# # A tenth table moved from row gathers to the one-hot fetch, with smaller one-hot and id buffers and four engines' schedules rearranged to match

A Trainium2 kernel in raw Bass, reviewed for correctness before it was run.

## The reference

~~~python
import numpy as np
import jax
import jax.numpy as jnp
def _softmax(x, axis=-1):
    return jax.nn.softmax(x, axis=axis)
def _gelu(x):
    return jax.nn.gelu(x, approximate=True)
def _silu(x):
    return jax.nn.silu(x)
def _sigmoid(x):
    return jax.nn.sigmoid(x)
def _layernorm(x, axis=-1, eps=1e-05):
    m = jnp.mean(x, axis=axis, keepdims=True)
    v = jnp.var(x, axis=axis, keepdims=True)
    return (x - m) / jnp.sqrt(v + eps)
def _scatter_add(tgt, idx, src, axis=0):
    return tgt.at[idx].add(src)
def _segment_sum(src, seg, n):
    return jax.ops.segment_sum(src, seg, n)
kernel_name = 'mk_dlrm_tower_d1_rec_r8_5e5980'
def setup_inputs(seed: int=0):
    np.random.seed(seed)
    _w = jnp.asarray
    def _rec_inputs():
        import jax
        import jax.numpy as jnp
        _tk = jax.random.key(seed)
        ids = jnp.stack([jax.random.randint(jax.random.fold_in(_tk, 200 + f), (2048,), 0, v, jnp.int32) for f, v in enumerate([1000, 1250, 12500, 125000, 1000, 1000, 12500, 1250, 1000, 12500, 12500, 12500, 1250, 1000, 12500, 1250, 12500, 1000, 12500, 1250, 1250, 1250, 1250, 1000, 1250, 1000])], axis=1)
        tbl_0 = 0.05 * jax.random.normal(jax.random.fold_in(_tk, 500 + 0), (1000, 128), jnp.float32)
        tbl_1 = 0.05 * jax.random.normal(jax.random.fold_in(_tk, 500 + 1), (1250, 128), jnp.float32)
        tbl_2 = 0.05 * jax.random.normal(jax.random.fold_in(_tk, 500 + 2), (12500, 128), jnp.float32)
        tbl_3 = 0.05 * jax.random.normal(jax.random.fold_in(_tk, 500 + 3), (125000, 128), jnp.float32)
        tbl_4 = 0.05 * jax.random.normal(jax.random.fold_in(_tk, 500 + 4), (1000, 128), jnp.float32)
        tbl_5 = 0.05 * jax.random.normal(jax.random.fold_in(_tk, 500 + 5), (1000, 128), jnp.float32)
        tbl_6 = 0.05 * jax.random.normal(jax.random.fold_in(_tk, 500 + 6), (12500, 128), jnp.float32)
        tbl_7 = 0.05 * jax.random.normal(jax.random.fold_in(_tk, 500 + 7), (1250, 128), jnp.float32)
        tbl_8 = 0.05 * jax.random.normal(jax.random.fold_in(_tk, 500 + 8), (1000, 128), jnp.float32)
        tbl_9 = 0.05 * jax.random.normal(jax.random.fold_in(_tk, 500 + 9), (12500, 128), jnp.float32)
        tbl_10 = 0.05 * jax.random.normal(jax.random.fold_in(_tk, 500 + 10), (12500, 128), jnp.float32)
        tbl_11 = 0.05 * jax.random.normal(jax.random.fold_in(_tk, 500 + 11), (12500, 128), jnp.float32)
        tbl_12 = 0.05 * jax.random.normal(jax.random.fold_in(_tk, 500 + 12), (1250, 128), jnp.float32)
        tbl_13 = 0.05 * jax.random.normal(jax.random.fold_in(_tk, 500 + 13), (1000, 128), jnp.float32)
        tbl_14 = 0.05 * jax.random.normal(jax.random.fold_in(_tk, 500 + 14), (12500, 128), jnp.float32)
        tbl_15 = 0.05 * jax.random.normal(jax.random.fold_in(_tk, 500 + 15), (1250, 128), jnp.float32)
        tbl_16 = 0.05 * jax.random.normal(jax.random.fold_in(_tk, 500 + 16), (12500, 128), jnp.float32)
        tbl_17 = 0.05 * jax.random.normal(jax.random.fold_in(_tk, 500 + 17), (1000, 128), jnp.float32)
        tbl_18 = 0.05 * jax.random.normal(jax.random.fold_in(_tk, 500 + 18), (12500, 128), jnp.float32)
        tbl_19 = 0.05 * jax.random.normal(jax.random.fold_in(_tk, 500 + 19), (1250, 128), jnp.float32)
        tbl_20 = 0.05 * jax.random.normal(jax.random.fold_in(_tk, 500 + 20), (1250, 128), jnp.float32)
        tbl_21 = 0.05 * jax.random.normal(jax.random.fold_in(_tk, 500 + 21), (1250, 128), jnp.float32)
        tbl_22 = 0.05 * jax.random.normal(jax.random.fold_in(_tk, 500 + 22), (1250, 128), jnp.float32)
        tbl_23 = 0.05 * jax.random.normal(jax.random.fold_in(_tk, 500 + 23), (1000, 128), jnp.float32)
        tbl_24 = 0.05 * jax.random.normal(jax.random.fold_in(_tk, 500 + 24), (1250, 128), jnp.float32)
        tbl_25 = 0.05 * jax.random.normal(jax.random.fold_in(_tk, 500 + 25), (1000, 128), jnp.float32)
        _rk = jax.random.fold_in(_tk, 7)
        r_dense_features = -0.000520686 + 1.00062 * jax.random.normal(jax.random.fold_in(_rk, 101), (2048, 128), jnp.float32)
        W_top1 = 0.0405887 * jax.random.normal(jax.random.fold_in(_tk, 801), (607, 512), jnp.float32)
        W_top2 = 0.0441942 * jax.random.normal(jax.random.fold_in(_tk, 802), (512, 256), jnp.float32)
        W_top3 = 0.0625 * jax.random.normal(jax.random.fold_in(_tk, 803), (256, 1), jnp.float32)
        b_top1 = jnp.zeros((512,), jnp.float32)
        b_top2 = jnp.zeros((256,), jnp.float32)
        return (r_dense_features, ids, tbl_0, tbl_1, tbl_2, tbl_3, tbl_4, tbl_5, tbl_6, tbl_7, tbl_8, tbl_9, tbl_10, tbl_11, tbl_12, tbl_13, tbl_14, tbl_15, tbl_16, tbl_17, tbl_18, tbl_19, tbl_20, tbl_21, tbl_22, tbl_23, tbl_24, tbl_25, W_top1, b_top1, W_top2, b_top2, W_top3)
    r_dense_features, ids, tbl_0, tbl_1, tbl_2, tbl_3, tbl_4, tbl_5, tbl_6, tbl_7, tbl_8, tbl_9, tbl_10, tbl_11, tbl_12, tbl_13, tbl_14, tbl_15, tbl_16, tbl_17, tbl_18, tbl_19, tbl_20, tbl_21, tbl_22, tbl_23, tbl_24, tbl_25, W_top1, b_top1, W_top2, b_top2, W_top3 = _rec_inputs()
    def _L0_rec_setup():
        import jax, jax.numpy as jnp
        import numpy as np
        F = 26
        N = F + 1
        _TRIU_I, _TRIU_J = np.triu_indices(N, k=1)
        key = jax.random.key(seed)
        k1, k2 = jax.random.split(key)
        B, D = (2048, 128)
        dense_features = jax.random.normal(k1, (B, D), dtype=jnp.float32)
        sparse_features = jax.random.normal(k2, (B, F, D), dtype=jnp.float32)
        return {'dense_features': dense_features, 'sparse_features': sparse_features}
    _L0_rec_all = _L0_rec_setup()
    _L0_rec_in = {k: v for k, v in _L0_rec_all.items() if k in ()}
    del _L0_rec_all
    return {'r_dense_features': r_dense_features, 'ids': ids, 'tbl_0': tbl_0, 'tbl_1': tbl_1, 'tbl_2': tbl_2, 'tbl_3': tbl_3, 'tbl_4': tbl_4, 'tbl_5': tbl_5, 'tbl_6': tbl_6, 'tbl_7': tbl_7, 'tbl_8': tbl_8, 'tbl_9': tbl_9, 'tbl_10': tbl_10, 'tbl_11': tbl_11, 'tbl_12': tbl_12, 'tbl_13': tbl_13, 'tbl_14': tbl_14, 'tbl_15': tbl_15, 'tbl_16': tbl_16, 'tbl_17': tbl_17, 'tbl_18': tbl_18, 'tbl_19': tbl_19, 'tbl_20': tbl_20, 'tbl_21': tbl_21, 'tbl_22': tbl_22, 'tbl_23': tbl_23, 'tbl_24': tbl_24, 'tbl_25': tbl_25, 'W_top1': W_top1, 'b_top1': b_top1, 'W_top2': W_top2, 'b_top2': b_top2, 'W_top3': W_top3}
def reference(r_dense_features, ids, tbl_0, tbl_1, tbl_2, tbl_3, tbl_4, tbl_5, tbl_6, tbl_7, tbl_8, tbl_9, tbl_10, tbl_11, tbl_12, tbl_13, tbl_14, tbl_15, tbl_16, tbl_17, tbl_18, tbl_19, tbl_20, tbl_21, tbl_22, tbl_23, tbl_24, tbl_25, W_top1, b_top1, W_top2, b_top2, W_top3):
    import jax
    import jax.numpy as jnp
    def _L0_rec_ref(dense_features, sparse_features):
        import jax, jax.numpy as jnp
        import numpy as np
        F = 26
        N = F + 1
        _TRIU_I, _TRIU_J = np.triu_indices(N, k=1)
        combined = jnp.concatenate([dense_features[:, None, :], sparse_features], axis=1)
        interactions = jnp.einsum('bnd,bmd->bnm', combined, combined)
        interactions_flat = interactions[:, _TRIU_I, _TRIU_J]
        return jnp.concatenate([dense_features, interactions_flat], axis=1)
    e = jnp.stack([tbl_0[ids[:, 0]], tbl_1[ids[:, 1]], tbl_2[ids[:, 2]], tbl_3[ids[:, 3]], tbl_4[ids[:, 4]], tbl_5[ids[:, 5]], tbl_6[ids[:, 6]], tbl_7[ids[:, 7]], tbl_8[ids[:, 8]], tbl_9[ids[:, 9]], tbl_10[ids[:, 10]], tbl_11[ids[:, 11]], tbl_12[ids[:, 12]], tbl_13[ids[:, 13]], tbl_14[ids[:, 14]], tbl_15[ids[:, 15]], tbl_16[ids[:, 16]], tbl_17[ids[:, 17]], tbl_18[ids[:, 18]], tbl_19[ids[:, 19]], tbl_20[ids[:, 20]], tbl_21[ids[:, 21]], tbl_22[ids[:, 22]], tbl_23[ids[:, 23]], tbl_24[ids[:, 24]], tbl_25[ids[:, 25]]], axis=1)
    z = _L0_rec_ref(r_dense_features, e)
    z = z.reshape(z.shape[0], -1)
    h = jnp.concatenate([z, r_dense_features], axis=1)
    h = jnp.maximum(h @ W_top1 + b_top1, 0.0)
    h = jnp.maximum(h @ W_top2 + b_top2, 0.0)
    y = h @ W_top3
    return y
_drawn_inputs = setup_inputs
def setup_inputs(seed=0):
    import zlib
    import numpy as np
    out = dict(_drawn_inputs(seed))
    spreads = {'b_top1': (0.0, 0.1), 'b_top2': (0.0, 0.1)}
    factors = {}
    for name, (base, spread) in spreads.items():
        noise = np.random.default_rng([zlib.crc32(name.encode()), seed]).standard_normal(out[name].shape)
        drawn = base * np.exp(spread * noise) if base else spread * noise
        out[name] = jnp.asarray(drawn.astype(out[name].dtype))
    for name, factor in factors.items():
        out[name] = (out[name] * factor).astype(out[name].dtype)
    return out
~~~

## The kernel before

This version deadlocked:

~~~text
DeadlockException: Deadlock detected!
simulate(): machine quiescent with 6 timeline(s) still parked — deadlock:
  core 0 I-1123: parked on SemWait { wait: SyncWait { sync_type: semaphore, id: 149, ant_name: Some("transposed"), wait_mode: sem_ge_reg, wait_value: None, wait_reg: Some("Pool_tmp_1120") }, receive_overhead_ns: 8 }
  core 0 I-3850: parked on SemWait { wait: SyncWait { sync_type: semaphore, id: 153, ant_name: Some("onehot_used"), wait_mode: sem_ge_reg, wait_value: None, wait_reg: Some("Activation_tmp_3847") }, receive_overhead_ns: 8 }
  core 0 I-3852: parked on DeviceAcquire { device: Engine { engine: Activation, component: WAIT_STAGE }, role: OTHER, parts: DeviceParts { mask: 65535, mode: 0 } }
  core 0 I-4698: parked on SemWait { wait: SyncWait { sync_type: semaphore, id: 104, ant_name: Some("ids_in0"), wait_mode: sem_ge_reg, wait_value: None, wait_reg: Some("DVE_tmp_4694") }, receive_overhead_ns: 11 }
  core 0 I-5150: parked on SemWait { wait: SyncWait { sync_type: semaphore, id: 164, ant_name: Some("y_kept"), wait_mode: sem_ge_reg, wait_value: None, wait_reg: Some("SP_tmp_231") }, receive_overhead_ns: 0 }
  core 0 I-5186: parked on SemWait { wait: SyncWait { sync_type: semaphore, id: 152, ant_name: Some("compared"), wait_mode: sem_ge_reg, wait_value: None, wait_reg: Some("PE_tmp_2574") }, receive_overhead_ns: 12 }
  Core 0: DVE waits for SP, SP waits for DVE.
  The program has branches, so an instruction said to be still to come may never run.
[cut]
~~~

~~~python
from contextlib import ExitStack
import concourse.bass as bass
from concourse import mybir
P = 128
ALU = mybir.AluOpType
ACT = mybir.ActivationFunctionType
F32 = mybir.dt.float32
I32 = mybir.dt.int32
U32 = mybir.dt.uint32
F32R = mybir.dt.float32r
VECTORS = 27
SPREAD = (1, 5, 6, 9, 14, 18, 24, 26, 2)
ORDER = [f for f in range(VECTORS) if f not in SPREAD] + list(SPREAD)
def dlrm_tower(nc, dense, ids, ids_by_item, tables, w1, w1_laid, b1, w2, b2, w3, out):
    B, D = dense.shape
    F = len(tables)
    N = F + 1
    H1, H2 = w1.shape[1], w2.shape[1]
    M1, M2 = H1 // P, H2 // P
    PAIRS = N * (N - 1) // 2
    R = 2 * P
    ROUNDS = B // R
    assert D == P and B % (2 * R) == 0 and w1.shape[0] == 2 * D + PAIRS and N == VECTORS
    PASSES = ROUNDS // 2
    Q = 4
    UNITS = 2
    QS = P // (UNITS * Q)
    COLS = 15
    JG = -(-COLS // Q)
    count = [min(JG, COLS - g * JG) for g in range(Q)]
    SECOND = 14
    merged = [(max(1, g * JG), min(12, g * JG + JG - 1) - max(1, g * JG) + 1) for g in range(Q)]
    PER_UNIT = Q * Q
    NA = ND = UNITS * PER_UNIT
    U = UNITS * 2
    NP = 32
    PAIR = 2 * N
    SLOT = 64
    assert QS * SLOT == 2 * 512 and PAIR <= SLOT
    NR = N - len(SPREAD)
    groups = [list(range(a, min(a + 4, NR))) for a in range(0, NR, 4)]
    NG = len(groups)
    X = len(SPREAD)
    V = tables[SPREAD[0] - 1].shape[0]
    KP = 125
    KH = 4
    KT = [tables[f - 1].shape[0] // KP for f in SPREAD]
    T0 = [sum(KT[:n]) for n in range(X + 1)]
    LONG, SHORT = max(KT), min(KT)
    assert all(tables[f - 1].shape[0] == KP * KT[n] for n, f in enumerate(SPREAD))
    PARTS = [{8: ((0, 4), (4, 4)), 10: ((0, 3), (3, 3), (6, 2), (8, 2))}[kt] for kt in KT]
    H0 = [sum(len(p) for p in PARTS[:n]) for n in range(X + 1)]
    H = H0[X]
    RING = 4
    NB = 3
    assert X == 9 and NG == 5 and H % RING == 0 and X % NB == 0
    with ExitStack() as ctx:
        def sb(name, shape, dt=F32):
            return ctx.enter_context(nc.sbuf_tensor(name, shape, dt))
        def ps(name, shape):
            return ctx.enter_context(nc.psum_tensor(name, shape, F32))
        def sem(name):
            return ctx.enter_context(nc.semaphore(name))
        ident = sb("ident", [P, P])
        idx_sb = sb("idx_sb", [P, 4, NR - 1], I32)
        idx = [idx_sb[:, v] for v in range(4)]
        rows = [sb(f"rows{u}", [P, NR, D]) for u in range(2)]
        vecs = [sb(f"vecs{s}", [P, 2, P, NP]) for s in range(2)]
        inter = sb("inter", [P, JG, P])
        x_hi = sb("x_hi", [P, JG + 1, R], F32R)
        x_lo = sb("x_lo", [P, JG + 1, R], F32R)
        w_hi = sb("w_hi", [P, JG + 1, H1], F32R)
        w_lo = sb("w_lo", [P, JG + 1, H1], F32R)
        w2_sb = sb("w2_sb", [P, M1, H2])
        small = sb("small", [P, M1 + 2 * M2])
        b1_sb, b2_sb, w3_sb = small[:, 0:M1], small[:, M1:M1 + M2], small[:, M1 + M2:]
        h1_sb = sb("h1_sb", [P, M1, R])
        h2_sb = h1_sb[:, 0:M2, :]
        w_dense1 = rows[1][:, NR - 8:NR - 4, :].rearrange("p s d -> p (s d)")
        w_dense2 = rows[1][:, NR - 4:NR, :].rearrange("p s d -> p (s d)")
        assert H1 == 4 * D
        ids_sb = sb("ids_sb", [P, NB, R], I32)
        y_wide = sb("y_wide", [P, 2 * R])
        y_sb = y_wide[0:1].rearrange("p (r n) -> p r n", r=2)
        unread = y_wide[64:P]
        row_of_i = [inter[:, n, 0:kt].bitcast(I32) for n, kt in enumerate((LONG, SHORT))]
        mask_i = inter[:, 2, 0:JG].bitcast(I32)
        mask_f = inter[:, 3, 0:JG]
        t_hi = sb("t_hi", [P, T0[X], D], F32R)
        t_lo = sb("t_lo", [P, T0[X], D], F32R)
        mask = sb("mask", [P, JG], I32)
        onehot = [sb(f"onehot{n}", [P, KH, R], F32R) for n in range(RING)]
        W_PIECES = ((0, 2), (4, 5), (2, 4))
        FIRST_W, DENSE_W, LAST_W = range(X, X + 3)
        PIECES = [0, 1, 2, 3, 4, 5, DENSE_W, *range(6, X), FIRST_W, LAST_W]
        N_PIECES = X + len(W_PIECES)
        SIZE = SHORT * D
        assert 8 * SIZE <= 2 * P * NP and SIZE == 2 * H1 == M1 * R and sorted(PIECES) == list(range(N_PIECES))
        def split_count(n):
            return PIECES.index(n) + 1
        def piece(n, hi):
            if n < X:
                return (t_hi if hi else t_lo)[0:KP, T0[n]:T0[n + 1]].rearrange("p t d -> p (t d)")
            a, b = W_PIECES[n - X]
            return (w_hi if hi else w_lo)[:, a:b, :].rearrange("p j n -> p (j n)")
        def staged_piece(n):
            if n < X:
                at = (n if n < 8 else (n - 8) * 2) * SIZE
                return vecs[1][:].rearrange("p t b n -> p (t b n)")[0:KP, at:at + KT[n] * D]
            if n == DENSE_W:
                return w_dense1
            return h1_sb[:].rearrange("p m r -> p (m r)")
        vec_ps = [ps(f"vec_ps{k}", [P, 512]) for k in range(2)]
        dots_ps = ps("dots_ps", [P, QS, SLOT])
        row_ps = ps("row_ps", [P, 512])
        row_of = {LONG: row_ps[:, 0:LONG], SHORT: row_ps[:, LONG:LONG + SHORT]}
        fetch_ps = ps("fetch_ps", [P, 512])[:, 0:R]
        mlp_ps = [ps(f"mlp_ps{m}", [P, 512])[:, 0:R] for m in range(2)]
        ident_set = sem("ident_set")
        ident_made = sem("ident_made")
        rows_counted = sem("rows_counted")
        rows_cast = sem("rows_cast")
        ids_in = [sem(f"ids_in{n}") for n in range(NB)]
        mask_begun = sem("mask_begun")
        mask_steps = sem("mask_steps")
        staged = [sem(f"staged{n}") for n in range(N_PIECES)]
        hi_made = sem("hi_made")
        lo_made = sem("lo_made")
        pads_zero = sem("pads_zero")
        dense_w_in = sem("dense_w_in")
        mlp_w_in = sem("mlp_w_in")
        dense_w_sum = sem("dense_w_sum")
        x_hi_made = sem("x_hi_made")
        x_lo_made = sem("x_lo_made")
        idx_in = [sem(f"idx_in{v}") for v in range(4)]
        dense_in = [sem(f"dense_in{u}") for u in range(2)]
        gathered = [[sem(f"gathered{u}_{k}") for k in range(NG)] for u in range(2)]
        tiles_begun = sem("tiles_begun")
        weights_left = sem("weights_left")
        pauses_begun = sem("pauses_begun")
        pauses_made = sem("pauses_made")
        transposed = sem("transposed")
        vecs_by_act = sem("vecs_by_act")
        vecs_by_dve = sem("vecs_by_dve")
        compared = sem("compared")
        onehot_used = sem("onehot_used")
        fetched = sem("fetched")
        dots_done = sem("dots_done")
        inter_by_act = sem("inter_by_act")
        inter_by_dve = sem("inter_by_dve")
        quadrants_begun = sem("quadrants_begun")
        h1_done = sem("h1_done")
        relu1_done = sem("relu1_done")
        h2_done = sem("h2_done")
        relu2_done = sem("relu2_done")
        y_done = sem("y_done")
        y_kept = sem("y_kept")
        y_free = sem("y_free")
        out_written = sem("out_written")
        def groups_of(tiles):
            return (tiles + 2) * NG
        def static(i):
            return isinstance(i, int)
        def items_made(i, r, k=0):
            return i * (2 * X) + (r + 1) * X + k
        def halves_made(i, r, k=0):
            return i * (2 * H) + (r + 1) * H + H0[k]
        def part_buffer(k, h):
            return onehot[(H0[k] + h) % RING]
        def ids_count(i, r, k):
            return i * (2 * (X // NB) * 16) + ((r + 1) * (X // NB) + k // NB + 1) * 16
        def passes(eng, step, last_step):
            step((0, 0), None)
            with eng.Fori(0, PASSES - 1) as i:
                step((i, 1), (i, 0))
                step((i + 1, 0), (i, 1))
            last_step(PASSES - 1)
        block = ctx.enter_context(nc.Block())
        @block.sync
        def _(sp):
            def load_idx(i, v):
                sp.dma_start(idx[v][:], ids[bass.ds(i * (4 * P) + v * P, P), :]).then_inc(idx_in[v], 16)
            def load_dense(i, v):
                u = v % 2
                sp.dma_start(rows[u][:, 0, :], dense[bass.ds(i * (4 * P) + v * P, P), :]).then_inc(dense_in[u], 16)
            def load_table(n):
                src = tables[SPREAD[n] - 1].rearrange("(p t) d -> p (t d)", t=KT[n])
                for a, b in ((0, 112), (112, KP)):
                    sp.dma_start(staged_piece(n)[a:b], src[a:b]).then_inc(staged[n], 16)
            def load_ids(i, r, k):
                r, k = r + k // X, k % X
                if not (static(i) and i == 0 and r == -1 and k < NB):
                    done = halves_made(i, r) + H0[k - NB + 1] if k >= NB else halves_made(i, r) - H + H0[X + k - NB + 1]
                    sp.wait_ge(compared, done)
                sp.dma_start(ids_sb[0:KP, k % NB, :],
                             ids_by_item[k:k + 1, bass.ds((i * 2 + r + 1) * R, R)].to_broadcast([KP, R])).then_inc(
                    ids_in[k % NB], 16)
            load_idx(0, 0)
            for k in range(NB):
                load_ids(0, -1, k)
            for n in range(8):
                load_table(n)
                if n < 2:
                    load_dense(0, n)
                    load_idx(0, n + 1)
            load_idx(0, 3)
            sp.dma_start(staged_piece(DENSE_W), w1_laid[:, 4 * H1:5 * H1]).then_inc(staged[DENSE_W], 16)
            sp.dma_start(w_dense2, w1[D + PAIRS:2 * D + PAIRS, :]).then_inc(dense_w_in, 16)
            sp.dma_start(staged_piece(FIRST_W), w1_laid[:, 0:2 * H1]).then_inc(staged[FIRST_W], 16)
            for k in range(NB, X + NB):
                load_ids(0, -1, k)
                for n in range(8, X):
                    if k == n - 3:
                        sp.wait_ge(lo_made, split_count((n - 8) * 2 + 1))
                        load_table(n)
            with nc.allow_non_contiguous_dma(reason="a few hundred numbers, once"):
                sp.dma_start(b1_sb, b1.rearrange("(m p) -> p m", p=P)).then_inc(mlp_w_in, 16)
                sp.dma_start(b2_sb, b2.rearrange("(m p) -> p m", p=P)).then_inc(mlp_w_in, 16)
                sp.dma_start(w3_sb, w3.rearrange("(m p) o -> p (m o)", p=P)).then_inc(mlp_w_in, 16)
            sp.dma_start(w2_sb[:], w2.rearrange("(m p) n -> p m n", p=P)).then_inc(mlp_w_in, 16)
            sp.wait_ge(lo_made, split_count(FIRST_W))
            sp.dma_start(staged_piece(LAST_W), w1_laid[:, 2 * H1:4 * H1]).then_inc(staged[LAST_W], 16)
            def refill(i, v):
                sp.wait_ge(transposed, i * (4 * NG) + groups_of(v + 1))
                load_dense(*((i, v + 2) if v < 2 else (i + 1, v - 2)))
                load_idx(i + 1, v)
            def write_y(i, r):
                sp.wait_ge(y_kept, i * 2 + r + 1)
                sp.dma_start(out[bass.ds((i * 2 + r) * R, R), :].rearrange("t o -> o t"), y_sb[:, r, :]).then_inc(
                    out_written, 16)
            def step(now, prev):
                i, r = now
                for k in range(NB, X + NB):
                    load_ids(i, r, k)
                    if k == 4:
                        refill(i, r * 2)
                    if k == 6:
                        refill(i, r * 2 + 1)
                    if k == 8 and prev:
                        write_y(*prev)
            def last_step(i):
                write_y(i, 0)
                write_y(i, 1)
            sp.sem_inc(out_written, 32)
            passes(sp, step, last_step)
            sp.wait_ge(out_written, 32 + 16 * ROUNDS)
        @block.gpsimd
        def _(pool):
            PAUSES = NR - 1
            def pause(i, v, n):
                if static(i) and i == 0 and v == 0 and n == 0:
                    pool.wait_ge(ident_made, 1)
                else:
                    pool.wait_ge(pauses_made, i * (4 * PAUSES) + v * PAUSES + n)
                pool.sem_inc(pauses_begun, 1)
                pool.memset(unread, 0.0).then_inc(pauses_made, 1)
            def gather_tile(i, v, first):
                pool.wait_ge(idx_in[v], i * 16 + 16)
                pool.wait_ge(transposed, i * (4 * NG) + groups_of(v - 1))
                pool.sem_inc(tiles_begun, 1)
                for k, group in enumerate(groups):
                    for s in group:
                        if s == NR - 8 and first and v == 1:
                            pool.wait_ge(lo_made, split_count(DENSE_W))
                            pool.sem_inc(weights_left, 1)
                        if ORDER[s]:
                            f = ORDER[s]
                            nc.gpsimd.indirect_dma_start(
                                out=rows[v % 2][:, s, :], out_offset=None, in_=tables[f - 1][:, :],
                                in_offset=bass.IndirectOffsetOnAxis(ap=idx[v][:, s - 1:s].bitcast(U32), axis=0),
                            ).then_inc(gathered[v % 2][k], 16)
                            pause(i, v, s - 1)
            for n, kt in enumerate((LONG, SHORT)):
                pool.iota(row_of_i[n], pattern=[[1, kt]], base=0, channel_multiplier=kt).then_inc(rows_counted, 1)
            pool.iota(mask_i, pattern=[[-1, JG]], base=0, channel_multiplier=1).then_inc(mask_begun, 1)
            pool.memset(ident[:], 1.0).then_inc(ident_set, 1)
            pool.wait_ge(ident_set, 1)
            pool.affine_select(out=ident[:], in_=ident[:], compare_op=ALU.is_equal, fill=0.0, base=0,
                               pattern=[[-1, P]], channel_multiplier=1).then_inc(ident_made, 1)
            for v in range(4):
                gather_tile(0, v, True)
            with pool.Fori(0, PASSES - 1) as i:
                for v in range(4):
                    gather_tile(i + 1, v, False)
        @block.tensor
        def _(pe):
            def transpose_rows(i, v, ks):
                u = v % 2
                for k in ks:
                    group = groups[k]
                    kk = v * NG + k
                    n_gathers = len([s for s in group if ORDER[s]])
                    pe.wait_ge(gathered[u][k], i * (32 * n_gathers) + (v // 2 + 1) * 16 * n_gathers)
                    if k == 0:
                        pe.wait_ge(dense_in[u], i * 32 + (v // 2 + 1) * 16)
                    freed = vecs_by_dve if kk % 2 else vecs_by_act
                    pe.wait_ge(freed, i * (2 * NG) + kk // 2 + 1)
                    for n, s in enumerate(group):
                        last = pe.transpose(vec_ps[kk % 2][:, n * P:(n + 1) * P], rows[u][:, s, :], ident[:])
                    last.then_inc(transposed, 1)
            def dots(i, v, u):
                vs = vecs[v // 2][:, v % 2]
                first = static(i) and i == 0 and v == 0
                if u == 0:
                    end = (v + 1) * NG
                    pe.wait_ge(vecs_by_act, i * (2 * NG) + (end + 1) // 2 + 1)
                    pe.wait_ge(vecs_by_dve, i * (2 * NG) + end // 2 + 1)
                    if v % 2 == 0:
                        pe.wait_ge(fetched, items_made(i, v // 2))
                    if first:
                        pe.wait_ge(pads_zero, 2)
                if not (first and u == 0):
                    pe.wait_ge(inter_by_act, i * (4 * NA) + v * NA + u * PER_UNIT)
                    pe.wait_ge(inter_by_dve, i * (4 * ND) + v * ND + u * PER_UNIT)
                for h in range(2):
                    for n in range(QS):
                        b = u * UNITS * 2 * QS + h * 2 * QS + n * 2
                        last = pe.matmul(dots_ps[h * 64:h * 64 + 64, n, 0:PAIR],
                                         vs[:, b:b + 2, :].rearrange("p b f -> p (b f)"), vs[:, b:b + 2, 0:N],
                                         start=True, stop=True)
                    last.then_inc(dots_done, 1)
            def fetch(i, r, k):
                items, before = items_made(i, r, k), halves_made(i, r, k)
                for h, (a, n) in enumerate(PARTS[k]):
                    pe.wait_ge(compared, before + h + 1)
                    if h == 0 and not (static(items) and items == 0):
                        pe.wait_ge(fetched, items)
                    for t in range(a, a + n):
                        for part in (t_hi, t_lo):
                            last = pe.matmul(fetch_ps, part[0:KP, T0[k] + t, :], part_buffer(k, h)[0:KP, t - a, :],
                                             start=(t == 0 and part is t_hi),
                                             stop=(t == KT[k] - 1 and part is t_lo))
                    last.then_inc(onehot_used, 1)
            def layer1(i, r, *ms):
                parts = i * 8 + (r + 1) * 4
                for m in ms:
                    if m == 0:
                        pe.wait_ge(lo_made, N_PIECES)
                        pe.wait_ge(x_hi_made, parts)
                        if not (static(i) and i == 0 and r == 0):
                            pe.wait_ge(y_kept, i * 2 + r)
                    elif m >= 2:
                        pe.wait_ge(relu1_done, i * (2 * M1) + r * M1 + m - 1)
                    for at in range(3 * (JG + 1)):
                        if at < 2 * (JG + 1):
                            jj, w, x = at // 2, (w_hi, w_lo)[at % 2], x_hi
                        else:
                            jj, w, x = at - 2 * (JG + 1), w_hi, x_lo
                            if m == 0 and jj == 0:
                                pe.wait_ge(x_lo_made, parts)
                        last = pe.matmul(mlp_ps[m % 2], w[:, jj, m * P:(m + 1) * P], x[:, jj, :],
                                         start=(at == 0), stop=(at == 3 * (JG + 1) - 1))
                    last.then_inc(h1_done, 1)
            def layer2(i, r, m):
                if m == 0:
                    pe.wait_ge(mlp_w_in, 64)
                    pe.wait_ge(relu1_done, i * (2 * M1) + (r + 1) * M1)
                for k in range(M1):
                    last = pe.matmul(mlp_ps[m], w2_sb[:, k, m * P:(m + 1) * P], h1_sb[:, k, :],
                                     start=(k == 0), stop=(k == M1 - 1))
                last.then_inc(h2_done, 1)
            def layer3(i, r):
                pe.wait_ge(relu2_done, i * (2 * M2) + (r + 1) * M2)
                for k in range(M2):
                    last = pe.matmul(mlp_ps[0][0:1], w3_sb[:, k:k + 1], h2_sb[:, k, :],
                                     start=(k == 0), stop=(k == M2 - 1))
                last.then_inc(y_done, 1)
            pe.sem_inc(transposed, groups_of(0))
            def step(now, prev):
                i, r = now
                v = r * 2
                if prev:
                    transpose_rows(i, v, (0, 1))
                    fetch(i, r, 0)
                    transpose_rows(i, v, (2, 3, 4))
                    layer1(*prev, 0)
                else:
                    for k in range(X):
                        pe.wait_ge(lo_made, split_count(k))
                        fetch(0, -1, k)
                        if k == 4:
                            pe.wait_ge(ident_made, 1)
                        if 4 <= k < 9:
                            transpose_rows(i, v, (k - 4,))
                    fetch(i, r, 0)
                dots(i, v, 0)
                fetch(i, r, 1)
                if prev:
                    layer1(*prev, 1)
                    layer1(*prev, 2)
                else:
                    transpose_rows(i, v + 1, (0, 1))
                fetch(i, r, 2)
                dots(i, v, 1)
                if prev:
                    transpose_rows(i, v + 1, (0, 1))
                if prev:
                    layer1(*prev, 3)
                transpose_rows(i, v + 1, (2, 3, 4))
                fetch(i, r, 3)
                dots(i, v + 1, 0)
                fetch(i, r, 4)
                if prev:
                    layer2(*prev, 0)
                fetch(i, r, 5)
                dots(i, v + 1, 1)
                fetch(i, r, 6)
                if prev:
                    layer2(*prev, 1)
                fetch(i, r, 7)
                fetch(i, r, 8)
                if prev:
                    layer3(*prev)
            def last_step(i):
                transpose_rows(i, 2, range(NG))
                layer1(i, 0, 0)
                dots(i, 2, 0)
                layer1(i, 0, 1, 2)
                dots(i, 2, 1)
                transpose_rows(i, 3, (0, 1))
                layer1(i, 0, 3)
                transpose_rows(i, 3, (2,))
                layer2(i, 0, 0)
                layer2(i, 0, 1)
                transpose_rows(i, 3, (3, 4))
                dots(i, 3, 0)
                layer3(i, 0)
                dots(i, 3, 1)
                layer1(i, 1, *range(M1))
                layer2(i, 1, 0)
                layer2(i, 1, 1)
                layer3(i, 1)
            passes(pe, step, last_step)
        def copy_vecs(eng, copy, i, v, k, done):
            kk = v * NG + k
            a, n = groups[k][0], len(groups[k])
            eng.wait_ge(transposed, i * (4 * NG) + groups_of(0) + kk + 1)
            copy(vecs[v // 2][:, v % 2, :, a:a + n],
                 vec_ps[kk % 2][:, 0:n * P].rearrange("p (f b) -> p b f", f=n)).then_inc(done, 1)
        def products_of(q, a, n):
            o = q % 2 * N
            return dots_ps[q * 32:q * 32 + N, :, o + a:o + a + n].rearrange("p s j -> p j s")
        def inter_of(u, q, g, a, n):
            return inter[g * 32:g * 32 + N, a:a + n, u * (Q * QS) + q * QS:u * (Q * QS) + (q + 1) * QS]
        def in_turn(x):
            return x.rearrange("p (h s two) -> p h two s", two=2, s=QS)
        @block.scalar
        def _(act):
            def copy_fetched(i, r, *ks):
                for k in ks:
                    act.wait_ge(onehot_used, halves_made(i, r, k) + len(PARTS[k]))
                    nc.scalar.copy(vecs[(r + 1) % 2][:, :, :, NR + k],
                                   fetch_ps.rearrange("p (t b) -> p t b", t=2)).then_inc(fetched, 1)
            act.sem_inc(vecs_by_act, 1)
            def split(n):
                act.wait_ge(staged[n], 32 if n < X else 16)
                if n == DENSE_W:
                    act.wait_ge(dense_w_sum, 1)
                nc.scalar.copy(piece(n, True), staged_piece(n)).then_inc(hi_made, 1)
            def take_vectors(i, v, *ks):
                for k in ks:
                    assert (v * NG + k) % 2 == 0
                    copy_vecs(act, nc.scalar.copy, i, v, k, vecs_by_act)
            def take_products(i, v, u):
                if u == 0 and not (static(i) and i == 0 and v == 0):
                    act.wait_ge(x_lo_made, i * 8 + v * 2)
                for q in range(Q):
                    act.wait_ge(dots_done, i * (8 * UNITS) + v * 2 * UNITS + u * 2 + q // 2 + 1)
                    for g in range(Q):
                        nc.scalar.copy(inter_of(u, q, g, 0, count[g]),
                                       products_of(q, g * JG, count[g])).then_inc(inter_by_act, 1)
            def split_input(i, v):
                mine = slice((v % 2) * P, (v % 2 + 1) * P)
                nc.scalar.copy(x_hi[:, JG, mine].rearrange("p (h two s) -> p h two s", two=2, s=QS),
                               in_turn(vecs[v // 2][:, v % 2, :, 0])).then_inc(x_hi_made, 1)
                act.wait_ge(inter_by_act, i * (4 * NA) + (v + 1) * NA)
                act.wait_ge(inter_by_dve, i * (4 * ND) + (v + 1) * ND)
                nc.scalar.copy(x_hi[:, 0:JG, mine], inter[:]).then_inc(x_hi_made, 1)
            def rectify1(i, r, *ms):
                for m in ms:
                    if m == 0:
                        act.wait_ge(mlp_w_in, 64)
                    act.wait_ge(h1_done, i * (2 * M1) + r * M1 + m + 1)
                    nc.scalar.activation(h1_sb[:, m, :], mlp_ps[m % 2], ACT.Relu,
                                         bias=b1_sb[:, m:m + 1]).then_inc(relu1_done, 1)
            def rectify2(i, r, *ms):
                for m in ms:
                    act.wait_ge(h2_done, i * (2 * M2) + r * M2 + M2)
                    nc.scalar.activation(h2_sb[:, m, :], mlp_ps[m], ACT.Relu,
                                         bias=b2_sb[:, m:m + 1]).then_inc(relu2_done, 1)
            def step(now, prev):
                i, r = now
                v = r * 2
                if prev:
                    take_vectors(i, v, 0)
                    copy_fetched(i, r, 0)
                    take_vectors(i, v, 2, 4)
                    rectify1(*prev, 0)
                else:
                    for n in range(2):
                        split(n)
                    for n in range(X):
                        copy_fetched(0, -1, n)
                        if n + 2 < X:
                            if n + 2 == 6:
                                split(DENSE_W)
                            split(n + 2)
                        if n in (4, 6, 8):
                            take_vectors(i, v, n - 4)
                    split(FIRST_W)
                    copy_fetched(i, r, 0)
                    act.wait_ge(pads_zero, 1)
                take_products(i, v, 0)
                copy_fetched(i, r, 1)
                if prev:
                    rectify1(*prev, 1, 2)
                else:
                    take_vectors(i, v + 1, 1)
                copy_fetched(i, r, 2)
                take_products(i, v, 1)
                if prev:
                    take_vectors(i, v + 1, 1)
                else:
                    split(LAST_W)
                if prev:
                    rectify1(*prev, 3)
                split_input(i, v)
                take_vectors(i, v + 1, 3)
                copy_fetched(i, r, 3)
                take_products(i, v + 1, 0)
                copy_fetched(i, r, 4, 5)
                take_products(i, v + 1, 1)
                copy_fetched(i, r, 6)
                if prev:
                    rectify2(*prev, 0, 1)
                split_input(i, v + 1)
                copy_fetched(i, r, 7, 8)
            def last_step(i):
                take_vectors(i, 2, 0, 2, 4)
                rectify1(i, 0, 0)
                take_products(i, 2, 0)
                rectify1(i, 0, 1, 2)
                take_products(i, 2, 1)
                take_vectors(i, 3, 1)
                rectify1(i, 0, 3)
                split_input(i, 2)
                rectify2(i, 0, 0, 1)
                take_vectors(i, 3, 3)
                take_products(i, 3, 0)
                take_products(i, 3, 1)
                split_input(i, 3)
                rectify1(i, 1, *range(M1))
                rectify2(i, 1, 0, 1)
            passes(act, step, last_step)
        @block.vector
        def _(dve):
            def compare(i, r, k, first=0, last=None):
                r, k = r + k // X, k % X
                before = halves_made(i, r, k)
                for h, (a, n) in list(enumerate(PARTS[k]))[first:last]:
                    if h == 0:
                        dve.wait_ge(ids_in[k % NB], ids_count(i, r, k))
                    if not (static(before) and before + h < RING):
                        dve.wait_ge(onehot_used, before + h - RING + 1)
                    dve.tensor_tensor(
                        part_buffer(k, h)[0:KP, 0:n],
                        ids_sb[0:KP, k % NB, :].rearrange("p (o r) -> p o r", o=1).to_broadcast([KP, n, R]),
                        row_of[KT[k]][0:KP, a:a + n].rearrange("p (t o) -> p t o", o=1).to_broadcast([KP, n, R]),
                        ALU.is_equal).then_inc(compared, 1)
            dve.sem_inc(vecs_by_dve, 1)
            dve.wait_ge(rows_counted, 2)
            for n, kt in enumerate((LONG, SHORT)):
                dve.tensor_copy(row_of[kt], row_of_i[n]).then_inc(rows_cast, 1)
            dve.wait_ge(rows_cast, 2)
            def split(n):
                dve.wait_ge(hi_made, split_count(n))
                dve.tensor_tensor(piece(n, False), staged_piece(n), piece(n, True).bitcast(F32),
                                  ALU.subtract).then_inc(lo_made, 1)
            def make_mask():
                dve.wait_ge(mask_begun, 1)
                dve.tensor_copy(mask_f, mask_i).then_inc(mask_steps, 1)
                dve.wait_ge(mask_steps, 1)
                for g in range(Q):
                    mine = slice(g * 32, (g + 1) * 32)
                    dve.tensor_scalar(mask_f[mine], mask_f[mine], -float(g * (32 + JG) + SECOND // 2), None,
                                      ALU.add).then_inc(mask_steps, 1)
                dve.wait_ge(mask_steps, Q + 1)
                dve.tensor_tensor(mask_f, mask_f, mask_f, ALU.mult).then_inc(mask_steps, 1)
                dve.wait_ge(mask_steps, Q + 2)
                dve.tensor_scalar(mask[:], mask_f, 40.0, None, ALU.is_gt).then_inc(mask_steps, 1)
                dve.wait_ge(mask_steps, Q + 3)
                dve.memset(inter[:], 0.0).then_inc(pads_zero, 1)
                dve.memset(vecs[0][:, :, :, N:], 0.0).then_inc(pads_zero, 1)
            def sum_dense_weights():
                dve.wait_ge(dense_w_in, 16)
                dve.wait_ge(staged[DENSE_W], 16)
                dense_part = staged_piece(DENSE_W)
                dve.tensor_tensor(dense_part, dense_part, w_dense2, ALU.add).then_inc(dense_w_sum, 1)
            def take_vectors(i, v, *ks):
                for k in ks:
                    assert (v * NG + k) % 2 == 1
                    copy_vecs(dve, dve.tensor_copy, i, v, k, vecs_by_dve)
            def merge_products(i, v, u):
                for q in range(Q):
                    dve.wait_ge(inter_by_act, i * (4 * NA) + v * NA + u * PER_UNIT + (q + 1) * Q)
                    dve.sem_inc(quadrants_begun, 1)
                    for g, (c, n) in enumerate(merged):
                        a = c - g * JG
                        dve.copy_predicated(
                            inter_of(u, q, g, a, n),
                            mask[g * 32:g * 32 + N, a:a + n].rearrange("p (j s) -> p j s", s=1).to_broadcast([N, n, QS]),
                            products_of(q, c + SECOND, n)).then_inc(inter_by_dve, 1)
            def split_input(i, v):
                mine = slice((v % 2) * P, (v % 2 + 1) * P)
                dve.wait_ge(x_hi_made, i * 8 + v * 2 + 1)
                turned = [x[:, JG, mine].rearrange("p (h two s) -> p h two s", two=2, s=QS) for x in (x_hi, x_lo)]
                dve.tensor_tensor(turned[1], in_turn(vecs[v // 2][:, v % 2, :, 0]), turned[0].bitcast(F32),
                                  ALU.subtract).then_inc(x_lo_made, 1)
                dve.wait_ge(x_hi_made, i * 8 + v * 2 + 2)
                dve.tensor_tensor(x_lo[:, 0:JG, mine], inter[:], x_hi[:, 0:JG, mine].bitcast(F32),
                                  ALU.subtract).then_inc(x_lo_made, 1)
            def keep_y(i, r):
                dve.wait_ge(y_done, i * 2 + r + 1)
                dve.wait_ge(out_written, i * 32 + r * 16 + 16)
                dve.sem_inc(y_free, 1)
                dve.tensor_copy(in_turn(y_sb[:, r, :]),
                                mlp_ps[0][0:1].rearrange("p (h two s) -> p h two s", two=2, s=QS)).then_inc(y_kept, 1)
            def step(now, prev):
                i, r = now
                v = r * 2
                if prev:
                    take_vectors(i, v, 1, 3)
                    compare(i, r, 1)
                    compare(i, r, 2)
                else:
                    compare(0, -1, 0)
                    make_mask()
                    for k in range(X):
                        if k == 5:
                            sum_dense_weights()
                        if k == 6:
                            split(DENSE_W)
                        split(k)
                        compare(0, -1, k, 2)
                        if k + 1 < X:
                            compare(0, -1, k + 1, 0, 2)
                        if k in (6, 8):
                            take_vectors(i, v, k - 5)
                    dve.wait_ge(lo_made, split_count(X - 1))
                    dve.memset(vecs[1][:, :, :, N:], 0.0)
                    compare(i, r, 0)
                    compare(i, r, 1)
                    compare(i, r, 2)
                    split(FIRST_W)
                merge_products(i, v, 0)
                if not prev:
                    take_vectors(i, v + 1, 0)
                compare(i, r, 3)
                merge_products(i, v, 1)
                if prev:
                    take_vectors(i, v + 1, 0)
                else:
                    split(LAST_W)
                take_vectors(i, v + 1, 2)
                split_input(i, v)
                take_vectors(i, v + 1, 4)
                compare(i, r, 4)
                compare(i, r, 5)
                merge_products(i, v + 1, 0)
                compare(i, r, 6)
                compare(i, r, 7)
                merge_products(i, v + 1, 1)
                compare(i, r, 8)
                split_input(i, v + 1)
                compare(i, r, 9)
                if prev:
                    keep_y(*prev)
            def last_step(i):
                take_vectors(i, 2, 1, 3)
                merge_products(i, 2, 0)
                merge_products(i, 2, 1)
                take_vectors(i, 3, 0, 2)
                split_input(i, 2)
                take_vectors(i, 3, 4)
                merge_products(i, 3, 0)
                keep_y(i, 0)
                merge_products(i, 3, 1)
                split_input(i, 3)
                keep_y(i, 1)
            passes(dve, step, last_step)
TABLES = [f"tbl_{f}" for f in range(26)]
INPUTS = ["r_dense_features", "ids", *TABLES, "W_top1", "b_top1", "W_top2", "b_top2", "W_top3"]
def columns_of_pairs():
    pairs = {}
    for c in range(15):
        for i in range(VECTORS):
            if 0 < (i - c) % VECTORS <= 13:
                pairs[i, c] = c
            elif 1 <= c <= 12 and i != c + 14:
                pairs[i, c] = c + 14
    assert len({frozenset(p) for p in ((i, j) for (i, _), j in pairs.items())}) == len(pairs) == 351
    return pairs
def lay_out_w1(w1):
    import numpy as np
    n, d = VECTORS, 128
    laid = np.zeros((128, 5, w1.shape[1]), w1.dtype)
    for (i, c), j in columns_of_pairs().items():
        g, jj = divmod(c, 4)
        a, b = sorted((ORDER[i], ORDER[j]))
        laid[32 * g + i, jj] = w1[d + a * n - a * (a + 1) // 2 + b - a - 1]
    laid[:, 4] = w1[:d]
    return laid.reshape(128, -1)
def kernel(**inputs):
    import numpy as np
    import concourse.bacc as bacc
    from concourse.bass_utils import run_bass_kernel_spmd
    nc = bacc.Bacc("TRN2", target_bir_lowering=False, num_devices=1, dynamic_dma_scratch_size=2048)
    given = {name: np.ascontiguousarray(inputs[name]) for name in INPUTS}
    given["W_top1_laid"] = lay_out_w1(given["W_top1"])
    ids = given["ids"]
    given["ids"] = np.concatenate([ids, ids[:256]])[:, [f - 1 for f in ORDER[1:VECTORS - len(SPREAD)]]]
    given["ids_by_item"] = np.concatenate([ids, ids[:256]])[:, [f - 1 for f in SPREAD]].T
    given = {name: np.ascontiguousarray(a) for name, a in given.items()}
    arrays, aps = {}, {}
    for name, a in given.items():
        arrays[f"in_{name}"] = a
        aps[name] = nc.dram_tensor(f"in_{name}", a.shape, mybir.dt.from_np(a.dtype), kind="ExternalInput").ap()
    batch = aps["r_dense_features"].shape[0]
    out = nc.dram_tensor("out", (batch, 1), F32, kind="ExternalOutput").ap()
    dlrm_tower(nc, aps["r_dense_features"], aps["ids"], aps["ids_by_item"], [aps[t] for t in TABLES], aps["W_top1"],
               aps["W_top1_laid"], aps["b_top1"], aps["W_top2"], aps["b_top2"], aps["W_top3"], out)
    r = run_bass_kernel_spmd(nc, [arrays], core_ids=[0])
    return r.results[0]["out"]
~~~

## The change

The kernel looks up some embedding tables with SBUF-resident one-hot matmuls instead of indirect row gathers. This version adds feature 8 (1250 rows) to that set, so each tile gathers 16 rows per item instead of 17. To pay for the extra table in SBUF, the one-hot ring shrinks to three buffers and the id buffers to two. The fetches, copies and compares are spread again over each round, some of them half an item at a time, and the result write now follows all id loads of its round.

~~~diff
--- before.py
+++ after.py
@@ -8,9 +8,9 @@
 I32 = mybir.dt.int32
 U32 = mybir.dt.uint32
 F32R = mybir.dt.float32r
 VECTORS = 27
-SPREAD = (1, 5, 6, 9, 14, 18, 24, 26, 2)
+SPREAD = (1, 5, 6, 9, 14, 18, 24, 26, 2, 8)
 ORDER = [f for f in range(VECTORS) if f not in SPREAD] + list(SPREAD)
 def dlrm_tower(nc, dense, ids, ids_by_item, tables, w1, w1_laid, b1, w2, b2, w3, out):
     B, D = dense.shape
     F = len(tables)
@@ -50,11 +50,11 @@
     assert all(tables[f - 1].shape[0] == KP * KT[n] for n, f in enumerate(SPREAD))
     PARTS = [{8: ((0, 4), (4, 4)), 10: ((0, 3), (3, 3), (6, 2), (8, 2))}[kt] for kt in KT]
     H0 = [sum(len(p) for p in PARTS[:n]) for n in range(X + 1)]
     H = H0[X]
-    RING = 4
-    NB = 3
-    assert X == 9 and NG == 5 and H % RING == 0 and X % NB == 0
+    RING = 3
+    NB = 2
+    assert X == 10 and NG == 5 and H % RING == 0 and X % NB == 0
     with ExitStack() as ctx:
         def sb(name, shape, dt=F32):
             return ctx.enter_context(nc.sbuf_tensor(name, shape, dt))
         def ps(name, shape):
@@ -235,10 +235,10 @@
                     if k == 4:
                         refill(i, r * 2)
                     if k == 6:
                         refill(i, r * 2 + 1)
-                    if k == 8 and prev:
-                        write_y(*prev)
+                if prev:
+                    write_y(*prev)
             def last_step(i):
                 write_y(i, 0)
                 write_y(i, 1)
             sp.sem_inc(out_written, 32)
@@ -393,23 +393,24 @@
                 fetch(i, r, 2)
                 dots(i, v, 1)
                 if prev:
                     transpose_rows(i, v + 1, (0, 1))
+                fetch(i, r, 3)
                 if prev:
                     layer1(*prev, 3)
                 transpose_rows(i, v + 1, (2, 3, 4))
-                fetch(i, r, 3)
+                fetch(i, r, 4)
                 dots(i, v + 1, 0)
-                fetch(i, r, 4)
+                fetch(i, r, 5)
                 if prev:
                     layer2(*prev, 0)
-                fetch(i, r, 5)
+                fetch(i, r, 6)
                 dots(i, v + 1, 1)
-                fetch(i, r, 6)
+                fetch(i, r, 7)
                 if prev:
                     layer2(*prev, 1)
-                fetch(i, r, 7)
                 fetch(i, r, 8)
+                fetch(i, r, 9)
                 if prev:
                     layer3(*prev)
             def last_step(i):
                 transpose_rows(i, 2, range(NG))
@@ -521,21 +522,22 @@
                 if prev:
                     take_vectors(i, v + 1, 1)
                 else:
                     split(LAST_W)
+                copy_fetched(i, r, 3)
                 if prev:
                     rectify1(*prev, 3)
                 split_input(i, v)
                 take_vectors(i, v + 1, 3)
-                copy_fetched(i, r, 3)
+                copy_fetched(i, r, 4)
                 take_products(i, v + 1, 0)
-                copy_fetched(i, r, 4, 5)
+                copy_fetched(i, r, 5, 6)
                 take_products(i, v + 1, 1)
-                copy_fetched(i, r, 6)
+                copy_fetched(i, r, 7)
                 if prev:
                     rectify2(*prev, 0, 1)
                 split_input(i, v + 1)
-                copy_fetched(i, r, 7, 8)
+                copy_fetched(i, r, 8, 9)
             def last_step(i):
                 take_vectors(i, 2, 0, 2, 4)
                 rectify1(i, 0, 0)
                 take_products(i, 2, 0)
@@ -630,9 +632,9 @@
                 v = r * 2
                 if prev:
                     take_vectors(i, v, 1, 3)
                     compare(i, r, 1)
-                    compare(i, r, 2)
+                    compare(i, r, 2, 0, 1)
                 else:
                     compare(0, -1, 0)
                     make_mask()
                     for k in range(X):
@@ -649,31 +651,36 @@
                     dve.wait_ge(lo_made, split_count(X - 1))
                     dve.memset(vecs[1][:, :, :, N:], 0.0)
                     compare(i, r, 0)
                     compare(i, r, 1)
-                    compare(i, r, 2)
                     split(FIRST_W)
+                    compare(i, r, 2, 0, 1)
                 merge_products(i, v, 0)
                 if not prev:
                     take_vectors(i, v + 1, 0)
+                compare(i, r, 2, 1)
                 compare(i, r, 3)
+                compare(i, r, 4, 0, 1)
                 merge_products(i, v, 1)
                 if prev:
                     take_vectors(i, v + 1, 0)
                 else:
                     split(LAST_W)
+                compare(i, r, 4, 1)
                 take_vectors(i, v + 1, 2)
                 split_input(i, v)
                 take_vectors(i, v + 1, 4)
-                compare(i, r, 4)
                 compare(i, r, 5)
+                compare(i, r, 6, 0, 1)
                 merge_products(i, v + 1, 0)
-                compare(i, r, 6)
+                compare(i, r, 6, 1)
                 compare(i, r, 7)
+                compare(i, r, 8, 0, 1)
                 merge_products(i, v + 1, 1)
-                compare(i, r, 8)
+                compare(i, r, 8, 1)
+                compare(i, r, 9)
+                compare(i, r, 10)
                 split_input(i, v + 1)
-                compare(i, r, 9)
                 if prev:
                     keep_y(*prev)
             def last_step(i):
                 take_vectors(i, 2, 1, 3)
~~~

## The check

The check is the build for the chip, then a run in the instruction-level simulator with its race detector on. The run must end, and the outputs must be finite and agree with the reference within bounds. The ways it can end:

A. it passes
B. a data race: two accesses to the same memory (SBUF, PSUM or DRAM) that nothing orders, a PSUM bank conflict among them
C. a semaphore race: a wait that different increments can meet, or an increment or clear that is not ordered with a wait and can change what the wait sees
D. deadlock or hang: instructions wait on each other for ever, whether the build finds the cycle, the simulator stops, or the run times out
E. NaN or inf turns up in an output or on the way
F. wrong values: finite, but they differ from the reference by more than the check allows
G. a read of memory that was never written or still holds another tile's data, or an access out of bounds
H. the build refuses the kernel: no space, an operand or instruction that the hardware rules do not allow, or a check of the builder such as low-precision accumulation
I. the chip stops the program with an error

## The review, before the run

**The old cycle.** SP waited for `y_kept` at `k == 8`. DVE reaches `keep_y` only after compares whose ids SP had not yet loaded. `write_y(*prev)` now follows the whole `load_ids` loop. The last load, k=11, waits for compares through item 9, and DVE issues all of those before `keep_y`. That cycle is gone.

**Constants.** X=10, KT = eight 8s and two 10s, and H0 = 0,2,…,16,20,24. H=24 is divisible by RING=3, and 10 by NB=2. NR=17 gives groups of 4,4,4,4,1, so NG=5. `N_PIECES` is 13.

**Ring of 3.** Half j waits for `onehot_used` ≥ j−2. Traced with round base 24:
- Half 28, `compare(i, r, 2, 0, 1)`, needs half 25. That is `fetch(i, r, 0)`, before the first dots.
- Half 32 (item 4) needs half 29, fetched before `dots(i, v, 1)`.
- Half 36 (item 6) needs half 33. `fetch(i, r, 4)` precedes `dots(i, v + 1, 0)`.
- Half 40 (item 8) needs half 37. `fetch(i, r, 6)` precedes `dots(i, v + 1, 1)`.
- Halves 41 to 49 follow the last merge. ACT reaches copies 8 and 9 after `split_input`, which needs only that merge.

In each case the PE fetch precedes the dots whose merge follows the compare on DVE. ACT's copies keep the same order as PE's fetches.

**Ids with two buffers.** Item k's load waits for item k−2's compare (`H0[k - NB + 1]`). The split compares (4,1), (6,1) and (8,1) precede the items that need them. `ids_count` gives five loads per buffer per round, which matches.

**First round.** Only items 0 and 1 of the next round are loaded before SP's wait for `split_count(FIRST_W)`. `compare(i, r, 2, 0, 1)` now comes after `split(FIRST_W)`, so this does not block. `split(9)`, `fetch(0, -1, 9)` and transpose group 4 all resolve. Table 9 stages over slots 2 and 3 after `lo_made` ≥ 4, and table 8 over slots 0 and 1 after ≥ 2.

**Gathers.** The dense weights occupy slots 9–16 of `rows[1]`, and the guard `s == NR - 8` fires at s=9. PAUSES is 16.

**Reuse of buffers.**
- `fetch_ps` is guarded by `fetched`.
- ACT's `split_input` still follows `rectify1(*prev, 3)`, so layer 1 has finished with `x_hi` and `x_lo`.
- The later DVE `split_input(i, v + 1)` is protected by ACT's `x_lo_made` wait before it rewrites `inter`.
- That `split_input` can now overlap the next round's `copy_fetched(…, 0)` on one `vecs` buffer. One reads column 0 and the other writes column 17, so no bytes are shared. ACT and DVE already write interleaved columns of one tile unordered in `copy_vecs`.
- `mlp_ps[0]` is guarded by `y_kept`, and each engine-shared PSUM bank keeps its old guard.

**Tail.** The last prefetch reads ids 2048–2303, and the ids are padded by 256. Eight writes meet the final `32 + 16 * ROUNDS`.

**Values.** `ORDER` drives the gathers, the ids and `lay_out_w1` alike. Columns 17–26 hold SPREAD in order. The hi/lo numerics are unchanged.

**Space.** Per partition: `t_hi`/`t_lo` 86016, `vecs` 65536, `w_hi`/`w_lo` 20480, `rows` 17408, `onehot` 12288, and the rest 25392, for a total of 227120 bytes. The SBUF page of the Trainium skill gives 224 KiB active before the DMA scratch. With `dynamic_dma_scratch_size=2048` that leaves 227328, so about 208 bytes are spare. This is the place that deserves the least trust, because padding or small built-in constants must fit there.

**Second doubt.** `out_written` is one semaphore for two result slots. `keep_y` n waits for writes up to n−2 while write n−1 may be in flight, so partial increments could mix. The Trainium skill's DMA page advises one semaphore per in-flight slot. The change leaves this pattern as it was, and in time the older write is a whole round earlier.

Chances: A 77%, B 4%, C 5%, D 4%, E 0.5%, F 2%, G 1%, H 6%, I 0.5%.

Forecast: A

## The result

The version failed with a semaphore race.

~~~text
SemaphoreRace: DVE (I-4842) waits for semaphore $166 out_written >= 48, which can be met by SP (I-278) (incremented it to 48) and also by SP (I-408) (incremented it to 64): on hardware the wait may pass after either.
~~~

## The repair

A later version passed the same check. Against the failing version:

~~~diff
--- before.py
+++ after.py
@@ -156,7 +156,7 @@
         y_done = sem("y_done")
         y_kept = sem("y_kept")
         y_free = sem("y_free")
-        out_written = sem("out_written")
+        out_written = [sem(f"out_written{r}") for r in range(2)]
         def groups_of(tiles):
             return (tiles + 2) * NG
         def static(i):
@@ -227,7 +227,7 @@
             def write_y(i, r):
                 sp.wait_ge(y_kept, i * 2 + r + 1)
                 sp.dma_start(out[bass.ds((i * 2 + r) * R, R), :].rearrange("t o -> o t"), y_sb[:, r, :]).then_inc(
-                    out_written, 16)
+                    out_written[r], 16)
             def step(now, prev):
                 i, r = now
                 for k in range(NB, X + NB):
@@ -241,9 +241,15 @@
             def last_step(i):
                 write_y(i, 0)
                 write_y(i, 1)
-            sp.sem_inc(out_written, 32)
+            for r in range(2):
+                sp.sem_inc(out_written[r], 16)
             passes(sp, step, last_step)
-            sp.wait_ge(out_written, 32 + 16 * ROUNDS)
+            for r in range(2):
+                sp.wait_ge(out_written[r], 16 + 16 * PASSES)
+            for n in range(NB):
+                sp.wait_ge(ids_in[n], 16 * (ROUNDS * (X // NB) + 1))
+            for v in range(2):
+                sp.wait_ge(idx_in[v], 16 * (PASSES + 1))
         @block.gpsimd
         def _(pool):
             PAUSES = NR - 1
@@ -623,7 +629,7 @@
                                   ALU.subtract).then_inc(x_lo_made, 1)
             def keep_y(i, r):
                 dve.wait_ge(y_done, i * 2 + r + 1)
-                dve.wait_ge(out_written, i * 32 + r * 16 + 16)
+                dve.wait_ge(out_written[r], i * 16 + 16)
                 dve.sem_inc(y_free, 1)
                 dve.tensor_copy(in_turn(y_sb[:, r, :]),
                                 mlp_ps[0][0:1].rearrange("p (h two s) -> p h two s", two=2, s=QS)).then_inc(y_kept, 1)
~~~

## Why

`out_written` is one semaphore for two result slots, and two writes can be pending on it at once. It begins with `sp.sem_inc(out_written, 32)`. Every `write_y` adds 16. Number the rounds n = 2i + r: write n takes the value from 32 + 16n to 48 + 16n. On DVE, `keep_y` waits with `dve.wait_ge(out_written, i * 32 + r * 16 + 16)`, which is 16n + 16. So `keep_y` n is meant to wait for write n−2, the last reader of the same half of `y_sb`.

The message fits one case. The threshold 48 is n = 2, `keep_y(1, 0)`, reached in trip i = 1 of the `Fori` in `passes`. The increment to 48 is write 0, `write_y(0, 0)`. The increment to 64 is write 1, `write_y(0, 1)`. Both are issued in trip i = 0.

Write 1 waits only for `sp.wait_ge(y_kept, i * 2 + r + 1)`, here 2, which the copy in `keep_y(0, 1)` gives. SP's other waits between the two writes concern `compared` and `transposed`; none is on the completion of write 0. After `keep_y(0, 1)`, DVE goes on towards `keep_y(1, 0)` while SP is free to issue write 1. So the wait for 48 has two open increments, ordered neither with each other nor, in the case of write 1, with the wait. Passing it does not prove that write 0 is finished.

The earlier thresholds are different. For n = 0 and n = 1 the initial 32 suffices. SP makes that increment before it issues the id loads of `step((0, 0), None)`, and DVE waits for some of those before it reaches any `keep_y`. This is consistent with the tool naming 48, but no run shows the reason.

The part of the repair that removes the fault is `out_written = [sem(f"out_written{r}") for r in range(2)]`, with its uses in `write_y`, the initial increments of 16 and `dve.wait_ge(out_written[r], i * 16 + 16)`. Now write (i, r) raises its own semaphore from 16i + 16 to 16i + 32. `keep_y(i, r)` needs 16i + 16, which is exactly write (i−1, r). The next increment on that semaphore waits for `y_kept` at 2i + r + 1, so it follows the copy behind this very wait. Only one increment can be open per wait. This is a cure, not a silencing: the wait now proves that the half of `y_sb` is free.

The final `16 + 16 * PASSES` is 80 for each slot and follows from the split. The old total, 32 + 16 · 8 = 160, counted every write and was sound.

The new end waits on `ids_in` and `idx_in` have nothing to do with this message. Their counts match all loads issued: 16 · 41 for each id buffer, 16 · 5 for index tiles 0 and 1. They also cover loads at the end that no engine waits for: the last id load into buffer 1 and the last index tiles 0 and 1. Whether the check would have objected without them is not run.

The faulty pattern is not new. The version before had the same lines, but there SP stopped at `if k == 8 and prev:` inside the load loop, ahead of the load for k = 9. DVE needed that load in `compare(i, r, 9)`, ahead of its first `keep_y`. No write was ever issued, so the pattern had never been exercised there. Moving `write_y` after the loop let the run reach it.

## On a chip

The Trainium skill's page on DMA bandwidth and descriptors says a DMA's 16 increments arrive piecemeal, that HWDGE posts those of unused engines at once, and that two DMAs in flight on one semaphore can satisfy a wait before the older one has landed. Write 0 is normally issued about a round before write 1; no chip run is shown.

## The review in hindsight

The review named the cause and chose another letter. Under "Second doubt" it had the count right: "`keep_y` n waits for writes up to n−2 while write n−1 may be in flight, so partial increments could mix", and it recalled the rule of one semaphore per in-flight slot. It then set the point aside with "The change leaves this pattern as it was, and in time the older write is a whole round earlier."

Both halves of that sentence are true, but neither settles the doubt. An unchanged pattern counts as tested only if the earlier version reached it. That version deadlocked at its first `write_y`, as the review's own first paragraph implies, so no increment of `out_written` after the initial 32 was made in it.

A round of elapsed time is not an order either. The review needed a line that makes write n−1 wait for write n−2, or makes it follow DVE's wait. `write_y` waits only on `y_kept` at 2i + r + 1, and `keep_y` n comes after that. For n = 2 this gives 48 and 64 as two open increments against the threshold 48, with no run needed. No line closed the doubt, so C deserved far more than 5%.

## What to carry to other kernels

When one semaphore counts DMAs from two or more buffers, list for each wait every increment that can be pending when the wait runs. If a later DMA may be issued before the wait has passed, and nothing orders it after the earlier one's completion, a threshold short of the full count of both does not prove that the earlier one has finished; look for a semaphore per slot, and check that the slot's next DMA is issued after the wait. Elapsed time between two DMAs does not order them. When a change removes a deadlock, treat all code behind the old stopping point as never run, even where its lines are unchanged.
